# A change to a kernel

A Trainium2 kernel in raw Bass. Each change is traced through the code before it is run; then its result is given, and at the end why.

## The inputs

From the reference program:

~~~python
kernel_name = 'mk_macaron_d1_jaxref_r8_b4f904'
~~~

The reference program's inputs, by name, type and shape:

~~~text
L0_attn_u: float32 [8, 512, 128]
L0_attn_WA: float32 [128, 128]
L0_attn_WB: float32 [128, 128]
L0_attn_WAf: float32 [128, 128]
L0_attn_WBf: float32 [128, 128]
L0_attn_w1: float32 [1, 128]
L0_attn_w2: float32 [1, 128]
L0_attn_b: float32 [1]
L0_attn_Wc: float32 [1, 128]
L0_ffn_centroids: float32 [64, 128]
L0_ffn_expert_biases: float32 [64]
L0_ffn_Ws_up: float32 [128, 64]
L0_ffn_Ws_down: float32 [64, 128]
L0_ffn_W_up: float32 [64, 128, 64]
L0_ffn_W_down: float32 [64, 64, 128]
~~~

## The kernel

This version passes the check below. Parts that the changes do not touch are left out, as marked.

~~~python
from contextlib import ExitStack
import concourse.bass as bass
from concourse import mybir
B, T, D = 8, 512, 128
E, F, TOPK = 64, 64, 8
P = 128
NB = T // P
R = P // E
# ... lines 9 to 17 stand in the diff
NPIECE = 4
JP = NJ // NPIECE
LN_EPS = 1e-5
# ... lines 21 to 66 stand in the diff
def build(nc, x, ident_in, cent_t, ebias, ws_up, ws_down, w_up, w_down, wb, wb_t, wbf, wbf_t, w1, w2, b_in, out):
    fp32, fp32r = mybir.dt.float32, mybir.dt.float32r
    ALU, ACT, AX = mybir.AluOpType, mybir.ActivationFunctionType, mybir.AxisListType
    ctx = ExitStack()
    with ctx:
        def sb(name, shape, dt=fp32):
            return ctx.enter_context(nc.sbuf_tensor(name, shape, dt))
        def sem(name):
            return ctx.enter_context(nc.semaphore(name))
        wu_raw, wd_raw = sb("wu_raw", [P, NJ, P]), sb("wd_raw", [P, NJ, P])
        wu_hi, wu_lo = sb("wu_hi", [P, NJ, P], fp32r), sb("wu_lo", [P, NJ, P], fp32r)
        wd_hi, wd_lo = sb("wd_hi", [P, NJ, P], fp32r), sb("wd_lo", [P, NJ, P], fp32r)
        SU, SDL, SDH = 0, 3 * F, 3 * F + D
        CE = SDH + D
        A1, A2 = CE + E, CE + E + AW
        I1, I2 = A2 + AW, A2 + 2 * AW
        SW = I2 + AW
        sm_raw = sb("sm_raw", [P, SW])
        sm_hi, sm_lo = sb("sm_hi", [P, SW], fp32r), sb("sm_lo", [P, SW], fp32r)
        wb_sb, wbf_sb = sb("wb_sb", [P, P]), sb("wbf_sb", [P, P])
        ident = sb("ident", [P, P])
        bias_b = sb("bias_b", [P, E])
        b_col, b_half = sb("b_col", [P, 1]), sb("b_half", [P, 1])
        neg_half = sb("neg_half", [P, NB])
# ... lines 91 to 98 stand in the diff
        normed = [sb(f"normed{k}", [P, NB, D]) for k in range(3)]
        xu, t1 = sb("xu", [P, NB, D]), sb("t1", [P, NB, D])
        y_sb = sb("y_sb", [P, T])
        stats = [sb(f"stats{k}", [P, NB, 6]) for k in range(3)]
        mv = [sb(f"mv{k}", [P, NB, 2]) for k in range(3)]
        var_eps = [sb(f"var_eps{k}", [P, NB]) for k in range(3)]
        rstd = [sb(f"rstd{k}", [P, NB]) for k in range(3)]
        th, gamma = sb("th", [P, NB]), sb("gamma", [P, NB])
        u_hi, u_lo = sb("u_hi", [P, T + 2], fp32r), sb("u_lo", [P, T + 2], fp32r)
        e0_hi, e0_lo = sb("e0_hi", [P, P], fp32r), sb("e0_lo", [P, P], fp32r)
        e1_hi, e1_lo = sb("e1_hi", [P, P], fp32r), sb("e1_lo", [P, P], fp32r)
        sig, biased, taken = sb("sig", [P, NB, E]), sb("biased", [P, NB, E]), sb("taken", [P, NB, E])
        top = sb("top", [P, NB, TOPK])
# ... lines 112 to 118 stand in the diff
        side0_rows = side0.rearrange("p (n d) -> p n d", n=NB)
        small_in = [sem(f"small_in{i}") for i in range(3)]
        wu_in, wd_in = [sem(f"wu_in{i}") for i in range(NPIECE)], [sem(f"wd_in{i}") for i in range(NPIECE)]
        consts_set, v_done, sm_hi_done, sm_lo_done = (sem(s) for s in ("consts_set", "v_done", "sm_hi_done", "sm_lo_done"))
        v_copied, half_b_done = sem("v_copied"), sem("half_b_done")
        w_hi_done, w_lo_done = sem("w_hi_done"), sem("w_lo_done")
        up_done, silu_done, gate_done, hi_done = (sem(s) for s in ("up_done", "silu_done", "gate_done", "hi_done"))
        lo_done = [sem("lo_done_vector"), sem("lo_done_pool")]
        down_done, y_copied, y_turned = sem("down_done"), sem("y_copied"), sem("y_turned")
        x_in_done, x_res_done, out_stored = sem("x_in_done"), sem("x_res_done"), sem("out_stored")
        stat_done, mv_done = [sem(f"stat_done{k}") for k in range(3)], [sem(f"mv_done{k}") for k in range(3)]
        eps_done, rstd_done = [sem(f"eps_done{k}") for k in range(3)], [sem(f"rstd_done{k}") for k in range(3)]
        norm_done = [sem(f"norm_done{k}") for k in range(3)]
        def pair(name):
            return [sem(f"{name}{q}") for q in range(2)]
        x_turned, x_hi_done, x_lo_done, aff_done = pair("x_turned"), pair("x_hi_done"), pair("x_lo_done"), pair("aff_done")
        sig_done, bias_done, top_done, taken_done = pair("sig_done"), pair("bias_done"), pair("top_done"), pair("taken_done")
        sel_done, sum_done, sum_eps_done, inv_done = pair("sel_done"), pair("sum_done"), pair("sum_eps_done"), pair("inv_done")
        dup_done, cw_turned, cw_done = pair("dup_done"), pair("cw_turned"), pair("cw_done")
        x1_done, xu_done, u_turned, u_hi_done, u_lo_done = (sem(s) for s in ("x1_done", "xu_done", "u_turned", "u_hi_done", "u_lo_done"))
        att_done, tanh_done, gamma_done, t1_done = (sem(s) for s in ("att_done", "tanh_done", "gamma_done", "t1_done"))
        x2_done, kept_done, out_done = sem("x2_done"), sem("kept_done"), sem("out_done")
# ... lines 141 to 153 stand in the diff
            eng.wait_ge(s, value)
            eng.sem_inc(held, 1)
        def rows(ap, n):
            return ap[:, n * P:(n + 1) * P]
        block = ctx.enter_context(nc.Block())
        @block.sync
        def _(sp):
            def rows_of(dram, c):
                return dram[bass.ds(c, 1), :, :].rearrange("o (n p) d -> p (o n) d", p=P)
            def load_x(c, wait=True):
                if wait:
                    sp.wait_ge(norm_done[0], c)
                sp.dma_start(x_in[:, :, :], rows_of(x, c)).then_inc(x_in_done, 16)
            def load_res(c, wait=True):
                if wait:
                    sp.wait_ge(x1_done, c)
                sp.dma_start(x_res[:, :, :], rows_of(x, c)).then_inc(x_res_done, 16)
            def store(c):
                sp.wait_ge(out_done, c + 1)
                sp.dma_start(rows_of(out, c), out_sb[:, :, :]).then_inc(out_stored, 16)
            load_x(0, wait=False)
            sp.dma_start(sm_raw[:, CE:CE + E], cent_t).then_inc(small_in[0], 16)
            sp.dma_start(ident[:, :], ident_in).then_inc(small_in[0], 16)
            sp.dma_start(bias_b[:, :], ebias.partition_broadcast(P)).then_inc(small_in[0], 16)
            for i in range(NPIECE):
                js = slice(i * JP, (i + 1) * JP)
# ... lines 180 to 183 left out
            load_res(1)
            with sp.Fori(2, B - 1) as c:
                load_x(c + 1)
                store(c - 2)
                sp.wait_ge(out_stored, 16 * (c - 1))
                load_res(c)
            store(B - 3)
            sp.wait_ge(out_stored, 16 * (B - 2))
            load_res(B - 1)
            store(B - 2)
            store(B - 1)
            sp.wait_ge(out_stored, 16 * B)
        @block.gpsimd
        def _(pool):
            def rstd_of(k, c):
                hold(pool, mv_done[k], c + 1)
                nc.gpsimd.tensor_scalar_add(var_eps[k][:, :], mv[k][:, :, 1], LN_EPS).then_inc(eps_done[k], 1)
                pool.wait_ge(eps_done[k], c + 1)
                nc.gpsimd.tensor_tensor(rstd[k][:, :], var_eps[k][:, :], neg_half[:, :], ALU.pow).then_inc(rstd_done[k], 1)
            def spread(q, n):
                pool.wait_ge(inv_done[q], n + 1)
                nc.gpsimd.tensor_tensor(
# ... lines 206 to 224 stand in the diff
                    if ph.at.get("gamma") == t:
                        hold(pool, tanh_done, ph.mid + 1)
                        nc.gpsimd.tensor_scalar(gamma[:, :], th[:, :], 0.5, 0.5, ALU.mult, ALU.add).then_inc(gamma_done, 1)
                    if ph.at.get("keep") == t:
                        if ph.post is not None:
                            pool.wait_ge(out_done, ph.post + 1)
                        hold(pool, x2_done, ph.keep + 1)
                        nc.gpsimd.tensor_copy(x2_kept[:, :, :], x2[:, :, :]).then_inc(kept_done, 1)
                    if ph.at.get("cw") == t:
                        spread(1 - ph.q, ph.prep[0])
# ... lines 235 to 240 stand in the diff
        def _(act):
            def x_high(q, n):
                act.wait_ge(x_turned[q], n + 1)
# ... lines 244 to 274 stand in the diff
                nc.scalar.copy(e0_hi[:, 0:1], side1[:, 0:1])
                nc.scalar.copy(e1_hi[:, P - 1:P], side1[:, T - 1:T]).then_inc(u_hi_done, 1)
            def phase(ph):
# ... lines 278 to 289 stand in the diff
                        sigmoid(1 - ph.q, ph.prep[0])
                    if ph.at.get("cw_copy") == t:
                        cw_copy(1 - ph.q, ph.prep[0])
                    if ph.at.get("u_hi") == t:
                        u_high(ph.mid)
                    if ph.at.get("tanh") == t:
                        act.wait_ge(att_done, ph.mid + 1)
                        nc.scalar.activation(th[:, :].unsqueeze(2), att[:, :, D:D + 1], ACT.Tanh, bias=b_half[:, :],
                                             scale=0.5).then_inc(tanh_done, 1)
            def split_high(hi, raw, arrived, i):
                js = slice(i * JP, (i + 1) * JP)
                act.wait_ge(arrived[i], 16)
                nc.scalar.copy(hi[:, js, :], raw[:, js, :]).then_inc(w_hi_done, 1)
            act.dma_start(sm_raw[:, SU + F:SU + 2 * F], ws_up).then_inc(small_in[1], 16)
            act.dma_start(sm_raw[0:F, SDL:SDL + D], ws_down).then_inc(small_in[1], 16)
            act.dma_start(sm_raw[F:P, SDH:SDH + D], ws_down).then_inc(small_in[1], 16)
            act.dma_start(sm_raw[:, A1:A1 + D], wb_t).then_inc(small_in[1], 16)
            act.dma_start(sm_raw[:, A2:A2 + D], wbf_t).then_inc(small_in[1], 16)
            act.dma_start(sm_raw[:, I1:I1 + D], ident_in).then_inc(small_in[1], 16)
            act.dma_start(sm_raw[:, I2:I2 + D], ident_in).then_inc(small_in[1], 16)
            act.wait_ge(consts_set, 1)
            act.dma_start(sm_raw[:, I1 + D:I1 + D + 1], w1).then_inc(small_in[2], 16)
            act.dma_start(sm_raw[:, I2 + D:I2 + D + 1], w2).then_inc(small_in[2], 16)
            act.dma_start(wb_sb[:, :], wb).then_inc(small_in[2], 16)
            act.dma_start(wbf_sb[:, :], wbf).then_inc(small_in[2], 16)
            act.dma_start(b_col[:, :], b_in.partition_broadcast(P)).then_inc(small_in[2], 16)
            for i in range(NPIECE):
                js = slice(i * JP, (i + 1) * JP)
                act.dma_start(wd_raw[:, js, :], w_down[:, js, :]).then_inc(wd_in[i], 16)
            act.wait_ge(small_in[0], 48)
            nc.scalar.copy(sm_hi[:, CE:CE + E], sm_raw[:, CE:CE + E]).then_inc(sm_hi_done, 1)
            x_high(0, 0)
            sigmoid(0, 0)
            for i in range(NPIECE):
                split_high(wu_hi, wu_raw, wu_in, i)
            act.wait_ge(v_copied, 2)
            nc.scalar.copy(sm_hi[:, 0:CE], sm_raw[:, 0:CE])
# ... lines 327 to 360 stand in the diff
                for m in range(NB):
                    last = nc.vector.max(top[:, m, :], biased[:, m, :])
                last.then_inc(top_done[q], 1)
            def take_top(q, n):
                hold(dve, top_done[q], n + 1)
                for m in range(NB):
                    last = nc.vector.match_replace(taken[:, m, :], top[:, m, :], biased[:, m, :], TAKEN)
                last.then_inc(taken_done[q], 1)
            def select(q, n):
                dve.wait_ge(taken_done[q], n + 1)
                nc.vector.scalar_tensor_tensor(w_sel[:, :, :], taken[:, :, :], TAKEN, sig[:, :, :],
                                               ALU.is_equal, ALU.mult).then_inc(sel_done[q], 1)
            def sum_up(q, n):
                dve.wait_ge(sel_done[q], n + 1)
                nc.vector.reduce_sum(w_sum[:, :], w_sel[:, :, :], axis=AX.X).then_inc(sum_done[q], 1)
            def add_eps(q, n):
                dve.wait_ge(sum_done[q], n + 1)
                nc.vector.tensor_scalar_add(w_eps[:, :], w_sum[:, :], SUM_EPS).then_inc(sum_eps_done[q], 1)
            def invert(q, n):
# ... lines 380 to 395 stand in the diff
                dve.wait_ge(w_hi_done, n)
                nc.vector.tensor_tensor(lo[:, js, :], raw[:, js, :], hi[:, js, :].bitcast(fp32),
                                        ALU.subtract).then_inc(w_lo_done, 1)
            def u_low(c):
                dve.wait_ge(u_hi_done, c + 1)
                for lo, hi, a, b, s in ((u_lo, u_hi, 1, T, 1), (e0_lo, e0_hi, 0, 1, 0), (e1_lo, e1_hi, P - 1, P, T - 1)):
                    last = nc.vector.tensor_tensor(lo[:, a:b], side1[:, s:s + b - a], hi[:, a:b].bitcast(fp32), ALU.subtract)
                last.then_inc(u_lo_done, 1)
            def last_sum(p, c):
                dve.wait_ge(y_turned, p)
                dve.wait_ge(kept_done, c + 1)
                nc.vector.scalar_tensor_tensor(out_sb[:, :, :], side0_rows, 0.5, x2_kept[:, :, :],
                                               ALU.mult, ALU.add).then_inc(out_done, 1)
            def phase(ph):
                q = 1 - ph.q
# ... lines 411 to 431 stand in the diff
                            step(q, n)
                    if ph.at.get("x1") == t:
                        dve.wait_ge(y_turned, ph.p)
# ... lines 435 to 461 stand in the diff
            nc.vector.memset(sm_raw[:, SU + 2 * F:SU + 3 * F], 0.0)
            nc.vector.memset(sm_raw[F:P, SDL:SDL + D], 0.0)
            nc.vector.memset(sm_raw[0:F, SDH:SDH + D], 0.0)
            nc.vector.memset(sm_raw[:, I1 + D:I1 + AW], 0.0)
            nc.vector.memset(sm_raw[:, I2 + D:I2 + AW], 0.0)
            for edge in (u_hi, u_lo):
                nc.vector.memset(edge[:, 0:1].bitcast(fp32), 0.0)
                nc.vector.memset(edge[:, T:T + 2].bitcast(fp32), 0.0)
            for edge in (e0_hi, e0_lo, e1_hi, e1_lo):
                last = nc.vector.memset(edge[:, :].bitcast(fp32), 0.0)
            last.then_inc(consts_set, 1)
# ... lines 473 to 478 stand in the diff
            x_low(0, 0)
            add_bias(0, 0)
            find_top(0, 0)
            take_top(0, 0)
            select(0, 0)
# ... lines 484 to 489 stand in the diff
            nc.vector.tensor_scalar_mul(b_half[:, :], b_col[:, :], 0.5).then_inc(half_b_done, 1)
            dve.wait_ge(v_done, 1)
            nc.vector.tensor_copy(sm_raw[:, A1 + D:A1 + AW], side0[:, 256:258]).then_inc(v_copied, 1)
            nc.vector.tensor_copy(sm_raw[:, A2 + D:A2 + AW], side0[:, 258:260]).then_inc(v_copied, 1)
            dve.wait_ge(sm_hi_done, 2)
            nc.vector.tensor_tensor(sm_lo[:, 0:CE], sm_raw[:, 0:CE], sm_hi[:, 0:CE].bitcast(fp32), ALU.subtract)
            nc.vector.tensor_tensor(sm_lo[:, A1:SW], sm_raw[:, A1:SW], sm_hi[:, A1:SW].bitcast(fp32),
                                    ALU.subtract).then_inc(sm_lo_done, 1)
            over_phases(dve, phase)
            dve.wait_ge(out_stored, 16 * (B - 1))
            last_sum(2 * B, B - 1)
        @block.tensor
        def _(pe):
            def split_product(o, a, b, start, stop):
                nc.tensor.matmul(o, a[0], b[0], start=start, stop=False)
                nc.tensor.matmul(o, a[0], b[1], start=False, stop=False)
                return nc.tensor.matmul(o, a[1], b[0], start=False, stop=stop)
            def small(a, b):
                return sm_hi[:, a:b], sm_lo[:, a:b]
            def turn(dst, src):
                for n in range(NB):
                    last = nc.tensor.transpose(rows(dst, n), src(n), ident[:, :])
                return last
            def turn_x(q, n, k, c):
                pe.wait_ge(norm_done[k], c + 1)
                turn(side1, lambda m: normed[k][:, m, :]).then_inc(x_turned[q], 1)
# ... lines 516 to 527 stand in the diff
            def attention(c):
                pe.wait_ge(u_lo_done, c + 1)
                for m in range(NB):
                    o, a = att[:, m, 0:AW], m * P
                    edge = m in (0, NB - 1)
                    split_product(o, (u_hi[:, a:a + P], u_lo[:, a:a + P]), small(A1, A1 + AW), True, False)
                    last = split_product(o, (u_hi[:, a + 1:a + 1 + P], u_lo[:, a + 1:a + 1 + P]),
                                         small(A2, A2 + AW), False, not edge)
                    if m == 0:
                        last = split_product(o, (e0_hi[:, :], e0_lo[:, :]), small(I1, I1 + AW), False, True)
                    if m == NB - 1:
# ... lines 539 to 545 stand in the diff
                    for h in range(2):
                        s, a = SU + F * (1 - h), h * HT
                        last = split_product(o[:, 0:HT], small(s, s + P), (x_hi[q][:, a:a + HT], x_lo[q][:, a:a + HT]), h == 0, h == 1)
# ... lines 549 to 567 stand in the diff
                q = 1 - ph.q
# ... lines 569 to 617 stand in the diff
            for t in range(SLOTS - LAG, NT):
                down_product(Phase(2 * B - 1, 1, {}), t)
            pe.wait_ge(out_done, B - 1)
            turn_y(2 * B)
def kernel(L0_attn_u, L0_attn_WA, L0_attn_WB, L0_attn_WAf, L0_attn_WBf, L0_attn_w1, L0_attn_w2, L0_attn_b, L0_attn_Wc,
           L0_ffn_centroids, L0_ffn_expert_biases, L0_ffn_Ws_up, L0_ffn_Ws_down, L0_ffn_W_up, L0_ffn_W_down):
    import numpy as np
    import concourse.bacc as bacc
    from concourse.bass_utils import run_bass_kernel_spmd
    def lay(a):
        return np.ascontiguousarray(a)
    WB, WBf = np.asarray(L0_attn_WB), np.asarray(L0_attn_WBf)
    w_up = np.asarray(L0_ffn_W_up).reshape(E, D, NJ, R).transpose(1, 2, 0, 3).reshape(D, NJ, P)
    w_down = np.asarray(L0_ffn_W_down).reshape(E, NJ, R, D).transpose(0, 2, 1, 3).reshape(P, NJ, D)
    arrays = {
        "x": lay(L0_attn_u), "ident": np.eye(P, dtype=np.float32), "cent_t": lay(np.asarray(L0_ffn_centroids).T),
        "ebias": lay(L0_ffn_expert_biases), "ws_up": lay(L0_ffn_Ws_up), "ws_down": lay(L0_ffn_Ws_down),
        "w_up": lay(w_up), "w_down": lay(w_down), "wb": lay(WB), "wb_t": lay(WB.T), "wbf": lay(WBf), "wbf_t": lay(WBf.T),
        "w1": lay(np.asarray(L0_attn_w1).reshape(D, 1)), "w2": lay(np.asarray(L0_attn_w2).reshape(D, 1)),
        "b": lay(L0_attn_b),
    }
    nc = bacc.Bacc("TRN2", target_bir_lowering=False, num_devices=1)
    args = [nc.dram_tensor(f"in_{k}", a.shape, mybir.dt.from_np(a.dtype), kind="ExternalInput").ap() for k, a in arrays.items()]
    out = nc.dram_tensor("out_0", (B, T, D), mybir.dt.float32, kind="ExternalOutput").ap()
    build(nc, *args, out)
    r = run_bass_kernel_spmd(nc, [{f"in_{k}": a for k, a in arrays.items()}], core_ids=[0])
    return r.results[0]["out_0"]
~~~

## The check

Each version is built for the chip and then run in the instruction-level simulator with its race detector on. The run must end, and the outputs must be finite and agree with the reference within bounds. A version can fail by a data race, a semaphore race, a deadlock, NaN or inf, wrong values, a read of memory that it has not written, or a refusal by the build. The simulator fills memory that was never written with NaN and refuses most reads of bytes that still belong to an earlier tile. The race detector takes semaphore waits and drains, with what follows from them, as order. Queue order serves between TensorE's matmuls and transposes, except in the row-tile case below; on another engine it does not order a compute instruction's write after an earlier compute instruction's read, whatever the distance. It also counts as data races, when nothing orders them, two engines on one PSUM bank and 32-partition quadrant, reads included; two matmuls from different row tiles of one tiling mode into one bank and quadrant; and two Pool instructions in which different Q7 cores both read or both write the same 16 partitions, the cores being counted from each operand's start partition. A wait on an engine's compute instruction covers its earlier compute instructions. Most reads of SBUF or PSUM bytes last written under another tensor's name are refused, padding included.

## Change 1, to the kernel above

~~~diff
--- before.py
+++ after.py
@@ -9,9 +9,11 @@
 NJ = F // R
 NT = NJ + 1
 HT = T // 2
-SLOTS = NT + 1
-RING = 4
-LAG = 5
+RING = 5
+SLOTS = -(-NT // RING) * RING
+LAG = RING + 1
+GRING = LAG + 1
+ORING = 4
 NLOW = (NT // 2 + 1, NT // 2)
 AW = D + 2
 AS = 256
@@ -21,46 +23,46 @@
 SUM_EPS = 1e-8
 TAKEN = -3.0e38
 class Phase:
-    def __init__(self, p, q, at, prep=None, norm0=None, mid=None, norm2=None, keep=None, post=None, first=False):
+    def __init__(self, p, q, at, prep=None, norm0=None, mid=None, norm2=None, keep=None, post=None, first=False, use=None):
         self.p, self.q, self.at, self.first = p, q, at, first
+        self.use = p // 2 if isinstance(p, int) else use
+        self.steady_a, self.steady_b = prep is not None and post is not None, prep is not None and mid is not None and norm2 is None
         self.prep, self.norm0, self.mid, self.norm2, self.keep, self.post = prep, norm0, mid, norm2, keep, post
 PREP = ("x_t", "x_hi", "x_lo", "aff", "sig", "bias", "max", "take", "gate", "sum", "eps", "inv", "cw", "cw_t", "cw_copy")
-MID = ("y_t", "x1", "u_stat", "u_aggr", "u_rstd", "u_norm", "xu", "u_t", "u_hi", "u_lo",
+MID = ("y_t", "x1", "stat1", "aggr1", "rstd1", "norm1", "xu", "u_t", "u_hi", "u_lo",
        "attn", "tanh", "gamma", "t1", "x2")
-def slots(names, tiles):
-    return dict(zip(names, tiles))
-AT_FIRST = {
-    **slots(("stat0", "aggr0", "rstd0", "norm0"), (1, 3, 4, 6)),
-    **slots(PREP, (9, 10, 11, 14, 15, 16, 17, 18, 19, 20, 21, 22, 23, 26, 27)),
+NORM0, NORM2 = ("stat0", "aggr0", "rstd0", "norm0"), ("stat2", "aggr2", "rstd2", "norm2")
+def places(names, at):
+    return dict(zip(names, at))
+AT_FIRST = places(PREP, (2, 3, 4, 8, 9, 10, 12, 14, 16, 18, 20, 21, 22, 25, 26))
+AT_MID_PREP = {
+    "y": 3,
+    **places(MID, (5, 6, (7, 8), 9, 9, (10, 11), 12, 13, 14, 14, 16, 17, 17, 17, (18, 19))),
+    **places(NORM2, ((20, 20), 21, 21, (22, 22))),
+    **places(PREP, (24, 24, 25, 27, 28, 28, 29, 29, 30, 30, 31, 31, 31, 33, 34)),
 }
-AT_MID_PREP = {
-    "y": 5,
-    **slots(MID, (6, 7, 8, 9, 9, 10, 11, 12, 13, 14, 15, 16, 16, 17, 17)),
-    **slots(("stat2", "aggr2", "rstd2", "norm2"), (18, 19, 19, 20)),
-    **slots(PREP, (22, 23, 23, 25, 26, 26, 27, 27, 28, 28, 29, 29, 29, 31, 32)),
-}
-AT_SECOND = {**AT_MID_PREP, "keep": 24, **slots(("stat0", "aggr0", "rstd0", "norm0"), (24, 25, 30, 32))}
+AT_SECOND = {**AT_MID_PREP, "keep": 24, **places(NORM0, ((0, 2), 3, 3, (4, 5)))}
 AT_STEADY_A = {
-    "y": 5, "aggr2": 0, "rstd2": 1, "norm2": 3, "y_t": 6, "out": 7,
-    **slots(PREP, (8, 9, 10, 13, 14, 15, 16, 17, 18, 19, 20, 21, 21, 24, 25)),
-    "keep": 11, **slots(("stat0", "aggr0", "rstd0", "norm0"), (23, 25, 26, 29)),
+    "y": 3, "y_t": 6, "out": 8, **places(NORM2[1:], (0, 1, (2, 4))),
+    **places(PREP, (7, 8, 10, 13, 14, 16, 18, 20, 22, 24, 26, 27, 28, 31, 32)),
+    "keep": 11, **places(NORM0, ((12, 14), 16, 17, (28, 30))),
 }
 AT_STEADY_B = {
-    "y": 5,
-    **slots(PREP, (1, 2, 3, 6, 7, 8, 9, 10, 11, 12, 14, 15, 15, 18, 19)),
-    **slots(MID, (12, 13, 14, 16, 17, 19, 20, 22, 23, 24, 27, 28, 28, 29, 31)),
-    "stat2": 33,
+    "y": 3,
+    **places(PREP, (1, 2, 4, 8, 9, 10, 14, 15, 17, 19, 20, 21, 22, 25, 26)),
+    **places(MID, (6, 8, (10, 12), 13, 14, (16, 18), 19, 21, 22, 24, 28, 29, 30, 30, (32, 33))),
+    "stat2": (34, 34),
 }
-AT_LAST = {"y": 5, "y_t": 6, "out": 7, "keep": 9}
+AT_LAST = {"y": 3, "y_t": 6, "out": 8, "keep": 9}
 def over_phases(eng, phase):
-    phase(Phase(0, 0, AT_FIRST, norm0=1, prep=(0, 0, 1), first=True))
+    phase(Phase(0, 0, AT_FIRST, prep=(0, 0, 1), first=True))
     phase(Phase(1, 1, AT_SECOND, mid=0, norm2=0, prep=(1, 2, 0), keep=0, norm0=2))
     phase(Phase(2, 0, AT_STEADY_B, prep=(1, 0, 2), mid=1))
     with eng.Fori(2, B - 1) as c:
-        phase(Phase(2 * c - 1, 1, AT_STEADY_A, norm2=c - 1, post=c - 2, prep=(c, 2, c - 1), keep=c - 1, norm0=c + 1))
-        phase(Phase(2 * c, 0, AT_STEADY_B, prep=(c, 0, c + 1), mid=c))
+        phase(Phase(2 * c - 1, 1, AT_STEADY_A, norm2=c - 1, post=c - 2, prep=(c, 2, c - 1), keep=c - 1, norm0=c + 1, use=c - 1))
+        phase(Phase(2 * c, 0, AT_STEADY_B, prep=(c, 0, c + 1), mid=c, use=c))
     c = B - 1
-    at = {k: v for k, v in AT_STEADY_A.items() if k not in ("stat0", "aggr0", "rstd0", "norm0")}
+    at = {k: v for k, v in AT_STEADY_A.items() if k not in NORM0}
     phase(Phase(2 * c - 1, 1, at, norm2=c - 1, post=c - 2, prep=(c, 2, c - 1), keep=c - 1))
     phase(Phase(2 * c, 0, AT_MID_PREP, mid=c, norm2=c, prep=(c, 2, c)))
     phase(Phase(2 * c + 1, 1, AT_LAST, post=c - 1, keep=c))
@@ -91,8 +93,8 @@
         x_hi = [sb(f"x_hi{q}", [P, T], fp32r) for q in range(2)]
         x_lo = [sb(f"x_lo{q}", [P, T], fp32r) for q in range(2)]
         cw = [sb(f"cw{q}", [P, T]) for q in range(2)]
-        gated = sb("gated", [P, RING // 2, T])
-        g_hi, g_lo = sb("g_hi", [P, RING, T], fp32r), sb("g_lo", [P, RING, T], fp32r)
+        gated = sb("gated", [P, ORING, T])
+        g_hi, g_lo = sb("g_hi", [P, GRING, T], fp32r), sb("g_lo", [P, GRING, T], fp32r)
         x_in, x_res = sb("x_in", [P, NB, D]), sb("x_res", [P, NB, D])
         x1, x2, x2_kept = sb("x1", [P, NB, D]), sb("x2", [P, NB, D]), sb("x2_kept", [P, NB, D])
         out_sb = sb("out_sb", [P, NB, D])
@@ -112,7 +114,7 @@
         w_sel, w_dup = sb("w_sel", [P, NB, E]), sb("w_dup", [P, NB, E, R])
         w_sum, w_eps, w_inv = sb("w_sum", [P, NB]), sb("w_eps", [P, NB]), sb("w_inv", [P, NB])
         up = [ctx.enter_context(nc.psum_tensor(f"up{i}", [P, T], fp32)) for i in range(RING)]
-        y_ps = [ctx.enter_context(nc.psum_tensor(f"y{q}", [P, T], fp32)) for q in range(2)]
+        y_ps = ctx.enter_context(nc.psum_tensor("y_ps", [P, T], fp32))
         side = ctx.enter_context(nc.psum_tensor("side", [P, 2 * T], fp32))
         side0, side1 = side[:, 0:T], side[:, T:2 * T]
         att = side[:, :].rearrange("p (n c) -> p n c", c=AS)
@@ -141,13 +143,15 @@
         held, power_set = sem("held"), sem("power_set")
         norm_from = [x_in, x1, x2]
         norm_from_done = [None, x1_done, x2_done]
-        def ring(q, t):
-            return (SLOTS * q + t) % RING
-        def before(q, t):
-            return (0, q, t) if t >= 0 else (1, 1 - q, t + SLOTS)
+        def before(t):
+            return (0, t) if t >= 0 else (1, t + SLOTS)
         def low_count(ph, t):
-            back, _, t = before(ph.q, t)
+            back, t = before(t)
             return NLOW[t % 2] * (ph.p - back) + t // 2 + 1
+        def halves(ph, name, t):
+            at = ph.at.get(name, ())
+            blocks = [n for h, a in enumerate(at) if a == t for n in range(h * NB // 2, (h + 1) * NB // 2)]
+            return blocks, bool(blocks) and blocks[-1] == NB - 1
         def width(t):
             return T if t < NJ else HT
         def hold(eng, s, value):
@@ -206,19 +210,17 @@
                     w_dup[:, :, :, :], w_sel[:, :, :].unsqueeze(3).to_broadcast([P, NB, E, R]),
                     w_inv[:, :].unsqueeze(2).unsqueeze(3).to_broadcast([P, NB, E, R]), ALU.mult).then_inc(dup_done[q], 1)
             def low_part(ph, t):
-                i = ring(ph.q, t)
+                i = t % GRING
                 pool.wait_ge(hi_done, NT * ph.p + t + 1)
-                nc.gpsimd.tensor_tensor(g_lo[:, i, :], gated[:, i // 2, :], g_hi[:, i, :].bitcast(fp32),
+                nc.gpsimd.tensor_tensor(g_lo[:, i, :], gated[:, t // 2 % ORING, :], g_hi[:, i, :].bitcast(fp32),
                                         ALU.subtract).then_inc(lo_done[1], 1)
             def phase(ph):
                 for t in range(SLOTS):
-                    if (t - 1) % 2 and t > 0:
+                    if (t - 1) % 2 and 0 < t <= NT:
                         low_part(ph, t - 1)
-                    for k, c in ((0, ph.norm0), (2, ph.norm2)):
+                    for k, c in ((0, ph.norm0), (1, ph.mid), (2, ph.norm2)):
                         if ph.at.get(f"rstd{k}") == t:
                             rstd_of(k, c)
-                    if ph.at.get("u_rstd") == t:
-                        rstd_of(1, ph.mid)
                     if ph.at.get("xu") == t:
                         pool.wait_ge(norm_done[1], ph.mid + 1)
                         nc.gpsimd.tensor_tensor(xu[:, :, :], x1[:, :, :], normed[1][:, :, :], ALU.add).then_inc(xu_done, 1)
@@ -235,6 +237,7 @@
             nc.gpsimd.memset(neg_half[:, :], -0.5).then_inc(power_set, 1)
             pool.wait_ge(power_set, 1)
             rstd_of(0, 0)
+            rstd_of(0, 1)
             spread(0, 0)
             over_phases(pool, phase)
         @block.scalar
@@ -244,31 +247,27 @@
                 nc.scalar.copy(x_hi[q][:, :], side1).then_inc(x_hi_done[q], 1)
             def sigmoid(q, n):
                 act.wait_ge(aff_done[q], n + 1)
-                nc.scalar.activation(sig[:, :, :], side0[:, 0:NB * E].rearrange("p (n e) -> p n e", n=NB),
+                nc.scalar.activation(sig[:, :, :], side1[:, 0:NB * E].rearrange("p (n e) -> p n e", n=NB),
                                      ACT.Sigmoid).then_inc(sig_done[q], 1)
             def cw_copy(q, n):
                 act.wait_ge(cw_turned[q], n + 1)
-                nc.scalar.copy(cw[q][:, :], side1).then_inc(cw_done[q], 1)
-            def down_count(ph, t):
-                return NT * ph.p + t + 1 if t >= 0 else NT * ph.p + min(t + 2, 0)
+                nc.scalar.copy(cw[q][:, :], side0).then_inc(cw_done[q], 1)
             def silu(ph, t):
-                q, i, w = ph.q, ring(ph.q, t), width(t)
+                i, w = t % RING, width(t)
                 act.wait_ge(up_done, NT * ph.p + t + 1)
                 nc.scalar.activation(up[i][:, 0:w], up[i][:, 0:w], ACT.Silu).then_inc(silu_done, 1)
             def high_part(ph, t):
-                i, w = ring(ph.q, t), width(t)
+                w = width(t)
                 if t < NJ:
                     act.wait_ge(gate_done, NJ * ph.p + t + 1)
                 else:
                     act.wait_ge(silu_done, NT * ph.p + t + 1)
-                if not (ph.first and t < RING):
-                    act.wait_ge(down_done, down_count(ph, t - RING))
-                src = gated[:, i // 2, 0:w] if t % 2 else up[i][:, 0:w]
-                nc.scalar.copy(g_hi[:, i, 0:w], src).then_inc(hi_done, 1)
-            def y_copy(p, q):
+                src = gated[:, t // 2 % ORING, 0:w] if t % 2 else up[t % RING][:, 0:w]
+                nc.scalar.copy(g_hi[:, t % GRING, 0:w], src).then_inc(hi_done, 1)
+            def y_copy(p):
                 act.wait_ge(down_done, NT * p)
                 act.wait_ge(y_turned, p - 1)
-                nc.scalar.copy(y_sb[:, :], y_ps[q][:, :]).then_inc(y_copied, 1)
+                nc.scalar.copy(y_sb[:, :], y_ps[:, :]).then_inc(y_copied, 1)
             def u_high(c):
                 act.wait_ge(u_turned, c + 1)
                 nc.scalar.copy(u_hi[:, 1:T], side1[:, 1:T])
@@ -278,12 +277,12 @@
                 for t in range(SLOTS):
                     if t < NT:
                         silu(ph, t)
-                    if t > 0:
+                    if 0 < t <= NT:
                         high_part(ph, t - 1)
-                    if ph.first and t % JP == 2 and t < NJ:
+                    if ph.first and t % JP == 1 and t < NJ:
                         split_high(wd_hi, wd_raw, wd_in, t // JP)
                     if ph.at.get("y") == t:
-                        y_copy(ph.p, 1 - ph.q)
+                        y_copy(ph.p)
                     if ph.at.get("x_hi") == t:
                         x_high(1 - ph.q, ph.prep[0])
                     if ph.at.get("sig") == t:
@@ -327,34 +326,36 @@
             nc.scalar.copy(sm_hi[:, A1:SW], sm_raw[:, A1:SW]).then_inc(sm_hi_done, 1)
             cw_copy(0, 0)
             over_phases(act, phase)
-            y_copy(2 * B, 1)
+            y_copy(2 * B)
         @block.vector
         def _(dve):
-            def stat(k, c):
+            def stat(k, c, blocks=range(NB), last=True):
                 if k == 0:
                     dve.wait_ge(x_in_done, 16 * (c + 1))
                 else:
                     dve.wait_ge(norm_from_done[k], c + 1)
-                for n in range(NB):
-                    last = nc.vector.bn_stats(stats[k][:, n, :], norm_from[k][:, n, :])
-                last.then_inc(stat_done[k], 1)
+                for n in blocks:
+                    made = nc.vector.bn_stats(stats[k][:, n, :], norm_from[k][:, n, :])
+                if last:
+                    made.then_inc(stat_done[k], 1)
             def aggr(k, c):
                 hold(dve, stat_done[k], c + 1)
                 for n in range(NB):
                     last = nc.vector.bn_aggr(mv[k][:, n, :], stats[k][:, n, :])
                 last.then_inc(mv_done[k], 1)
-            def norm(k, c):
+            def norm(k, c, blocks=range(NB), last=True):
                 dve.wait_ge(rstd_done[k], c + 1)
-                for n in range(NB):
-                    last = nc.vector.tensor_scalar(normed[k][:, n, :], norm_from[k][:, n, :], mv[k][:, n, 0:1],
+                for n in blocks:
+                    made = nc.vector.tensor_scalar(normed[k][:, n, :], norm_from[k][:, n, :], mv[k][:, n, 0:1],
                                                    rstd[k][:, n:n + 1], ALU.subtract, ALU.mult)
-                last.then_inc(norm_done[k], 1)
+                if last:
+                    made.then_inc(norm_done[k], 1)
             def x_low(q, n):
                 dve.wait_ge(x_hi_done[q], n + 1)
                 nc.vector.tensor_tensor(x_lo[q][:, :], side1, x_hi[q][:, :].bitcast(fp32), ALU.subtract).then_inc(x_lo_done[q], 1)
             def add_bias(q, n):
                 dve.wait_ge(sig_done[q], n + 1)
-                nc.vector.tensor_tensor(biased[:, :, :], side0[:, 0:NB * E].rearrange("p (n e) -> p n e", n=NB),
+                nc.vector.tensor_tensor(biased[:, :, :], side1[:, 0:NB * E].rearrange("p (n e) -> p n e", n=NB),
                                         bias_b[:, :].unsqueeze(1).to_broadcast([P, NB, E]), ALU.add).then_inc(bias_done[q], 1)
             def find_top(q, n):
                 hold(dve, bias_done[q], n + 1)
@@ -380,16 +381,14 @@
                 dve.wait_ge(sum_eps_done[q], n + 1)
                 nc.vector.reciprocal(w_inv[:, :], w_eps[:, :]).then_inc(inv_done[q], 1)
             def gate(ph, t):
-                i = ring(ph.q, t)
+                i = t % RING
                 dve.wait_ge(silu_done, NT * ph.p + t + 1)
-                if t % 2 and not (ph.first and t < RING):
-                    dve.wait_ge(lo_done[1], low_count(ph, t - RING))
-                nc.vector.tensor_tensor(gated[:, i // 2, :] if t % 2 else up[i][:, :], up[i][:, :], cw[ph.q][:, :],
+                nc.vector.tensor_tensor(gated[:, t // 2 % ORING, :] if t % 2 else up[i][:, :], up[i][:, :], cw[ph.q][:, :],
                                         ALU.mult).then_inc(gate_done, 1)
             def low_part(ph, t):
-                i, w = ring(ph.q, t), width(t)
+                i, w = t % GRING, width(t)
                 dve.wait_ge(hi_done, NT * ph.p + t + 1)
-                nc.vector.tensor_tensor(g_lo[:, i, 0:w], up[i][:, 0:w], g_hi[:, i, 0:w].bitcast(fp32),
+                nc.vector.tensor_tensor(g_lo[:, i, 0:w], up[t % RING][:, 0:w], g_hi[:, i, 0:w].bitcast(fp32),
                                         ALU.subtract).then_inc(lo_done[0], 1)
             def split_low(lo, raw, hi, i, n):
                 js = slice(i * JP, (i + 1) * JP)
@@ -411,21 +410,22 @@
                 n = ph.prep[0] if ph.prep else None
                 for t in range(SLOTS):
                     if t == 0:
-                        use = ph.p // 2 if isinstance(ph.p, int) else (ph.p - ph.q) // 2
-                        dve.wait_ge(cw_done[ph.q], use + 1)
+                        dve.wait_ge(cw_done[ph.q], ph.use + 1)
                     if t < NJ:
                         gate(ph, t)
-                    if t % 2:
+                    if t % 2 and t <= NT:
                         low_part(ph, t - 1)
-                    if ph.first and t % JP == 3 and t < NJ:
+                    if ph.first and t % JP == 2 and t < NJ:
                         split_low(wd_lo, wd_raw, wd_hi, t // JP, NPIECE + t // JP + 1)
-                    for k, c in ((0, ph.norm0), (2, ph.norm2 if ph.norm2 is not None else ph.mid)):
-                        if ph.at.get(f"stat{k}") == t:
-                            stat(k, c)
+                    for k, c in ((0, ph.norm0), (1, ph.mid), (2, ph.norm2 if ph.norm2 is not None else ph.mid)):
+                        blocks, last = halves(ph, f"stat{k}", t)
+                        if blocks:
+                            stat(k, c, blocks, last)
                         if ph.at.get(f"aggr{k}") == t:
                             aggr(k, c)
-                        if ph.at.get(f"norm{k}") == t:
-                            norm(k, c)
+                        blocks, last = halves(ph, f"norm{k}", t)
+                        if blocks:
+                            norm(k, c, blocks, last)
                     for name, step in (("x_lo", x_low), ("bias", add_bias), ("max", find_top), ("take", take_top),
                                        ("gate", select), ("sum", sum_up), ("eps", add_eps), ("inv", invert)):
                         if ph.at.get(name) == t:
@@ -435,27 +435,23 @@
                         dve.wait_ge(x_res_done, 16 * (ph.mid + 1))
                         nc.vector.scalar_tensor_tensor(x1[:, :, :], side0_rows, 0.5, x_res[:, :, :],
                                                        ALU.mult, ALU.add).then_inc(x1_done, 1)
-                    if ph.at.get("u_stat") == t:
-                        stat(1, ph.mid)
-                    if ph.at.get("u_aggr") == t:
-                        aggr(1, ph.mid)
-                    if ph.at.get("u_norm") == t:
-                        norm(1, ph.mid)
                     if ph.at.get("u_lo") == t:
                         u_low(ph.mid)
                     if ph.at.get("t1") == t:
                         dve.wait_ge(tanh_done, ph.mid + 1)
                         nc.vector.tensor_tensor(t1[:, :, :], att[:, :, 0:D], normed[1][:, :, :],
                                                 ALU.subtract).then_inc(t1_done, 1)
-                    if ph.at.get("x2") == t:
+                    blocks, last = halves(ph, "x2", t)
+                    if blocks:
                         dve.wait_ge(t1_done, ph.mid + 1)
                         dve.wait_ge(gamma_done, ph.mid + 1)
                         dve.wait_ge(xu_done, ph.mid + 1)
                         dve.wait_ge(kept_done, ph.mid)
-                        for m in range(NB):
-                            last = nc.vector.scalar_tensor_tensor(x2[:, m, :], t1[:, m, :], gamma[:, m:m + 1], xu[:, m, :],
+                        for m in blocks:
+                            made = nc.vector.scalar_tensor_tensor(x2[:, m, :], t1[:, m, :], gamma[:, m:m + 1], xu[:, m, :],
                                                                   ALU.mult, ALU.add)
-                        last.then_inc(x2_done, 1)
+                        if last:
+                            made.then_inc(x2_done, 1)
                     if ph.at.get("out") == t:
                         last_sum(ph.p, ph.post)
             nc.vector.memset(sm_raw[:, SU:SU + F], 0.0)
@@ -473,6 +469,8 @@
             stat(0, 0)
             aggr(0, 0)
             norm(0, 0)
+            stat(0, 1)
+            aggr(0, 1)
             dve.wait_ge(sm_hi_done, 1)
             nc.vector.tensor_tensor(sm_lo[:, CE:CE + E], sm_raw[:, CE:CE + E], sm_hi[:, CE:CE + E].bitcast(fp32),
                                     ALU.subtract).then_inc(sm_lo_done, 1)
@@ -484,6 +482,8 @@
             sum_up(0, 0)
             add_eps(0, 0)
             invert(0, 0)
+            dve.wait_ge(x_turned[0], 1)
+            norm(0, 1)
             for i in range(NPIECE):
                 split_low(wu_lo, wu_raw, wu_hi, i, i + 1)
             dve.wait_ge(small_in[2], 80)
@@ -516,12 +516,12 @@
             def affinities(q, n):
                 pe.wait_ge(x_lo_done[q], n + 1)
                 for m in range(NB):
-                    last = split_product(side0[:, m * E:(m + 1) * E], (rows(x_hi[q], m), rows(x_lo[q], m)),
+                    last = split_product(side1[:, m * E:(m + 1) * E], (rows(x_hi[q], m), rows(x_lo[q], m)),
                                          small(CE, CE + E), True, True)
                 last.then_inc(aff_done[q], 1)
             def turn_cw(q, n):
                 pe.wait_ge(dup_done[q], n + 1)
-                turn(side1, lambda m: w_dup[:, m, :, :].rearrange("p e r -> p (e r)")).then_inc(cw_turned[q], 1)
+                turn(side0, lambda m: w_dup[:, m, :, :].rearrange("p e r -> p (e r)")).then_inc(cw_turned[q], 1)
             def turn_y(p):
                 pe.wait_ge(y_copied, p)
                 turn(side0, lambda m: rows(y_sb, m)).then_inc(y_turned, 1)
@@ -539,7 +539,7 @@
                         last = split_product(o, (e1_hi[:, :], e1_lo[:, :]), small(I2, I2 + AW), False, True)
                 last.then_inc(att_done, 1)
             def up_product(ph, t):
-                q, o = ph.q, up[ring(ph.q, t)]
+                q, o = ph.q, up[t % RING]
                 if t < NJ:
                     last = split_product(o[:, :], (wu_hi[:, t, :], wu_lo[:, t, :]), (x_hi[q][:, :], x_lo[q][:, :]), True, True)
                 else:
@@ -549,19 +549,20 @@
                 last.then_inc(up_done, 1)
             def down_product(ph, t):
                 pe.wait_ge(lo_done[t % 2], low_count(ph, t))
-                _, q, t = before(ph.q, t)
-                i, w = ring(q, t), width(t)
+                t = before(t)[1]
+                i, w = t % GRING, width(t)
                 g = (g_hi[:, i, 0:w], g_lo[:, i, 0:w])
                 if t < NJ:
-                    last = split_product(y_ps[q][:, :], (wd_hi[:, t, :], wd_lo[:, t, :]), g, t == 0, False)
+                    last = split_product(y_ps[:, :], (wd_hi[:, t, :], wd_lo[:, t, :]), g, t == 0, False)
                 else:
                     for h in range(2):
                         s, a = (SDL, SDH)[h], h * HT
-                        last = split_product(y_ps[q][:, a:a + HT], small(s, s + D), g, False, h == 1)
+                        last = split_product(y_ps[:, a:a + HT], small(s, s + D), g, False, h == 1)
                 last.then_inc(down_done, 1)
             def free_bank(ph, t):
-                if before(ph.q, t)[2] % 2:
-                    pe.wait_ge(gate_done, NJ * ph.p + t + 1 if t >= 0 else NJ * ph.p + t + 2)
+                back, tile = before(t)
+                if tile % 2:
+                    pe.wait_ge(gate_done, NJ * (ph.p - back) + tile + 1)
                 else:
                     pe.wait_ge(lo_done[0], low_count(ph, t))
             def phase(ph):
@@ -569,49 +570,51 @@
                 for t in range(SLOTS):
                     if ph.first and t % JP == LAG and t < NJ:
                         pe.wait_ge(w_lo_done, NPIECE + t // JP + 1)
-                    if t != LAG - 1 and not (ph.first and t < LAG):
+                    if before(t - LAG)[1] < NT and not (ph.first and t < LAG):
+                        if t == LAG:
+                            pe.wait_ge(y_copied, ph.p)
                         down_product(ph, t - LAG)
                     if ph.first and t < NJ and t % JP == 0:
                         pe.wait_ge(w_lo_done, t // JP + 1)
                     if t == 0:
-                        use = ph.p // 2 if isinstance(ph.p, int) else (ph.p - ph.q) // 2
-                        pe.wait_ge(x_lo_done[ph.q], use + 1)
-                    if t != RING - 1 and t < NT and not (ph.first and t < RING):
+                        pe.wait_ge(x_lo_done[ph.q], ph.use + 1)
+                    if t < NT and before(t - RING)[1] < NT and not (ph.first and t < RING):
                         free_bank(ph, t - RING)
                     if t < NT:
                         up_product(ph, t)
                     if ph.at.get("x_t") == t:
-                        if ph.mid is None or ph.norm2 is None:
-                            prev = ph.prep[0] if ph.q else ph.prep[0]
-                            pe.wait_ge(cw_done[ph.q], (prev if ph.q else prev) + (0 if ph.q else 1))
                         turn_x(q, *ph.prep)
                     if ph.at.get("aff") == t:
-                        if ph.post is not None:
-                            pe.wait_ge(out_done, ph.post + 1)
                         affinities(q, ph.prep[0])
                     if ph.at.get("y_t") == t:
-                        if ph.mid is not None and ph.norm2 is None:
-                            pe.wait_ge(bias_done[q], ph.prep[0] + 1)
+                        if ph.steady_a:
+                            pe.wait_ge(t1_done, ph.norm2 + 1)
+                        else:
+                            pe.wait_ge(cw_done[ph.q], ph.use + 1)
                         turn_y(ph.p)
                     if ph.at.get("cw_t") == t:
+                        if ph.steady_a:
+                            pe.wait_ge(out_done, ph.post + 1)
+                        if ph.first:
+                            pe.wait_ge(cw_done[0], 1)
                         turn_cw(q, ph.prep[0])
                     if ph.at.get("u_t") == t:
-                        if ph.norm2 is None:
-                            pe.wait_ge(cw_done[q], ph.prep[0] + 1)
-                        else:
-                            pe.wait_ge(cw_done[ph.q], ph.p // 2 + 1)
+                        if ph.steady_b:
+                            pe.wait_ge(bias_done[q], ph.prep[0] + 1)
                         pe.wait_ge(norm_done[1], ph.mid + 1)
                         turn(side1, lambda m: normed[1][:, m, :]).then_inc(u_turned, 1)
                     if ph.at.get("attn") == t:
+                        if ph.steady_b:
+                            pe.wait_ge(cw_done[q], ph.prep[0] + 1)
                         attention(ph.mid)
             pe.wait_ge(small_in[0], 48)
             turn_x(0, 0, 0, 0)
             pe.wait_ge(sm_lo_done, 1)
             affinities(0, 0)
             pe.wait_ge(small_in[2], 80)
-            pe.wait_ge(bias_done[0], 1)
             nc.tensor.matmul(side0[:, 256:258], wb_sb[:, :], sm_raw[:, I1 + D:I1 + AW], start=True, stop=True)
             nc.tensor.matmul(side0[:, 258:260], wbf_sb[:, :], sm_raw[:, I2 + D:I2 + AW], start=True, stop=True).then_inc(v_done, 1)
+            pe.wait_ge(v_copied, 2)
             turn_cw(0, 0)
             pe.wait_ge(sm_lo_done, 2)
             over_phases(pe, phase)
~~~

### Trace

1. The diff, hunk by hunk.
- Constants: RING=5, SLOTS=ceil(33/5)*5=35, LAG=6, GRING=7, ORING=4 (NJ=32, NT=33).
- Phase gains `use`, `steady_a` and `steady_b`. Slot tables are redone; stats, norm and x2 get half positions. Phase 0 loses norm0.
- `gated` has 4 slots, `g_hi`/`g_lo` 7. PSUM has `up` x5, one `y_ps` and `side` of 2 banks.
- `ring` goes; `before` changes and `halves` is new.
- Pool: new indices, slot limits, `rstd_of(0, 1)` in setup.
- ACT: sigmoid reads side1, cw_copy reads side0, the `down_done` wait in `high_part` goes.
- DVE: half blocks, add_bias on side1, the `lo_done[1]` wait in `gate` goes, setup gains stat/aggr/norm of (0, 1).
- PE: affinities on side1, turn_cw on side0, new waits on y_copied, t1_done, cw_done, bias_done and v_copied.

2. Space. PSUM: 5+1+2 = 8 banks, exactly full. SBUF per partition: weights 6*16384=98304; sm 3*1032*4=12384; x_hi/x_lo/cw 12288; gated 8192; g_hi/g_lo 28672; the ten [P,NB,D] buffers from x_in to normed, xu and t1 are 6 singles plus 3 plus 2, so 22528; y_sb 2048; u and e 6160; the rest about 9 KB. The sum is near 199.5 KB against about 212992 bytes. It fits with more than 5 KiB spare.

3. Do ring indices match across phases? Position t in the next phase is t+35. 35%5=0 and 35%7=0, and 16 odd tiles fill 4 `gated` slots evenly. Positions 33 and 34 hold no tile. ACT and DVE stop at `t <= NT`; tile 32 is finished at slot 33. The low counts are 17 even and 16 odd per phase, as in NLOW.

4. `g_hi` reuse without the `down_done` wait. `high_part(t)` follows silu(t), which follows `up_done`(t). PE issues up(t) at slot t, after down(t-6) in that slot and down(t-7) in slot t-1. Waiting on up_done covers the earlier PE work. Wrap: tile 1 replaces tile 29, whose down runs at slot 0; tile 4 replaces tile 32, whose down runs at slot 3. `g_lo` follows `hi_done`, so it is ordered likewise. Closed.

5. `gated` reuse without the lo wait. Tile 9 replaces tile 1. PE at slot 9 has already waited `lo_done[1]` for tile 1 in down(1) at slot 7. Wrap: tile 7 replaces tile 31, whose down is at slot 2. Tile 5 replaces tile 29, down at slot 0. gate(t) waits silu(t), behind up(t). Closed.

6. `up` reuse. free_bank runs for t=0,1,2 with tiles 30,31,32: `lo_done[0]` 17(p-1)+16, `gate_done` 32(p-1)+32, `lo_done[0]` 17(p-1)+17. At t=3 and 4 it is skipped. Bank 3 last held tile 28, whose low part down(28) awaited at slot 34. Bank 4 last held tile 29, whose low part, behind its gate, down(29) awaited at slot 0. Both are ordered.

7. Single `y_ps`. Phase p runs downs 29..32 of p-1 at slots 0..3, skips slots 4 and 5, and at slot 6 executes `pe.wait_ge(y_copied, ph.p)` before tile 0. ACT's y_copy at slot 3 waits `down_done` 33p, which slot 3 of PE supplies before up(3). Phase 0 waits for 0. The tail, range(29,33), completes 528 = 33*16. No cycle and no bank clash.

8. Setup. stat(0,1) overwrites stats[0]; norm(0,0) before it waited rstd, hence aggr(0,0). aggr(0,1) overwrites mv[0] read by norm(0,0): `hold(dve, stat_done...)` for 2 covers the earlier DVE work. rstd is rewritten after mv_done 2, also covered. norm(0,1) writes normed[0] after `x_turned[0]` 1. Pool issues rstd_of(0,1) before spread, so there is no stall. The issue of load_x(1) lies in left-out lines; the visible `load_x` needs only norm_done[0] 1. Phase 0's turn_x with c=1 finds norm_done[0]=2.

9. side0 and side1 in setup. The v matmuls write side0 while sigmoid and add_bias use side1, a different bank. turn_cw(0,0) waits v_copied 2. Phase 0's x_t at slot 2 overwrites side1: v_copied comes after add_bias on DVE, and add_bias waited for sigmoid. Its cw_t waits `cw_done[0]` 1. Ordered.

10. Phase 1. y_t waits cw_done[1] 1. u_t writes side1 behind norm_done[1], which follows add_bias(1,0). attention waits u_lo_done, covering the x1 read of side0 and the u reads of side1. x_t at 24 waits norm_done[2], after t1. cw_t at 33 follows dup, inv, t1.

11. Steady B, p=2, c=1. x_t at 1: the previous turn_cw waited dup, behind add_bias. y_t waits cw_done[0] use+1=2. x1 reads side0 at 8; cw_t at 25 is behind inv at DVE slot 21, after x1. u_t waits `bias_done[q]` 2. attention waits `cw_done[q]` 2 before it overwrites side0. Steady A: y_t waits t1_done norm2+1, x_t waits norm_done[2] after t1, cw_t waits out_done post+1. In the loop, use=c-1 for q=1 and c for q=0; the copies carry n=c-1 and n=c. Phases 13, 14 and 15 give uses 6, 7, 7. Phase 15 has no prep, so y_t waits cw_done[1] 8, supplied by phase 14.

12. Halves. `(18, 19)` gives blocks 0,1 then 2,3, and the increment comes only with block 3, covering the rest. `(34, 34)` gives all four at once. Does x2 in B overwrite values norm2 still reads? It waits t1_done, a later DVE instruction than that norm, and kept_done mid covers the Pool copy. The PREP and MID tables all have 15 entries for 15 names.

13. Cycles by slot. PE slot t needs DVE at most through the start of slot t-4, so a wait is safe if its source has the same or an earlier slot. Tight pairs: aggr2 21, rstd2 21, norm2 22; u_hi 14, u_lo 14, attn 16; tanh 17, gamma 17, t1 17; inv 31, cw 31, cw_t 33, cw_copy 34. In A: aggr2 0, rstd2 1, norm2 2 and 4, x_t 7. All run forward.

14. Weights in phase 0. ACT splits at 1, 9, 17, 25, DVE at 2, 10, 18, 26; PE waits at 6, 14, 22, 30 for w_lo_done 5..8, just before tiles 0, 8, 16, 24. Ordered.

15. Operands: Pool touches only SBUF; DVE and ACT write PSUM in fp32. The riskiest new access is the g_hi overwrite, closed by `act.wait_ge(up_done, NT * ph.p + t + 1)` behind PE's queue order. No fault was found; the forecast is a pass, with residual risk in the dense side-bank schedule.

Verdict before the run: it passes the check (chance of passing: 87 in 100).

### Result

The version failed with a data race.

~~~text
RaceCondition: Single-core race (core 0)
READ(g_hi) without proper synchronization with prior op WRITE(g_hi) which is Activation instruction #94, but this READ is only synchronized with Activation instructions through #92.
Prior Instruction I-740 : ACT TensorCopy wait:S[gate_done]>=30 out=[dt.float32r@g_hi_set+512:[[3584, 128], [1, 512]]] in=[dt.float32@gated_set+1024:[[2048, 128], [1, 512]]]  update:S[hi_done]++1
Current Instruction I-3842 :  PE Matmult wait:S[lo_done_vector]>=15 out=[dt.float32@y_ps_set:[[512, 128], [1, 512]]] in=[dt.float32r@g_hi_set+512:[[3584, 128], [1, 512]], dt.float32r@wd_hi_set+3712:[[4096, 128], [1, 128]]] start_tensor_calc=False stop_tensor_calc=False tile_size=(128, 128) tile_position=(0, 0) 
~~~

## Trying a fix

The read lies at g_hi+512, ring slot 1, beside wd_hi+3712, so it is tile 29 (29*128=3712; 29%7=1). I-740 is ACT's high part of tile 29, after gate_done 30. Tile 29's low part is Pool's and raises lo_done[1], yet PE waits lo_done_vector>=15. In `down_product` the position is -6: `low_count` converts it to tile 29 and returns 15, but `lo_done[t % 2]` takes parity from the unconverted position. SLOTS was 34, which preserved parity; the change makes it 35, so all four wrapped tiles, 29 to 32, choose the wrong semaphore. The repair must select the semaphore by tile, which also restores the order that g_hi, gated and bank reuse lean on. `free_bank` already converts first, and 35 slots keep the rings aligned, so only this wait needs mending.

~~~diff
--- before.py
+++ after.py
@@ -549,5 +549,5 @@
                 last.then_inc(up_done, 1)
             def down_product(ph, t):
-                pe.wait_ge(lo_done[t % 2], low_count(ph, t))
+                pe.wait_ge(lo_done[before(t)[1] % 2], low_count(ph, t))
                 t = before(t)[1]
                 i, w = t % GRING, width(t)
~~~

Tile 29 now waits lo_done[1] for 16(p-1)+15, raised behind hi_done of that tile; tiles 30, 31 and 32 wait 17(p-1)+16, 16(p-1)+16 and 17(p-1)+17 on their own producers. These come from slots 30 to 33 of the previous phase, so no cycle appears. No space or count changes. The remaining risk is a second race in the rearranged side banks or setup, which the early stop would have hidden. Chance of passing: 82 in 100.

The patched version passed the check.

The run confirms that choosing by wrapped tile orders every read, and that the patched version has no other race and no hang in the simulator; the patched version was not run on a chip. The patch cures the fault and gives nothing up. The cause's "restores the order that g_hi, gated and bank reuse lean on" is too wide: g_hi overwrites are held by `up_done` and PE's queue, and bank 4 by DVE, which gates tile 29 before tile 28's low part.

## Why change 1 failed

The rule comes from the code and the message: a wait must count an increment that comes after the producer's write, here that of the tile's own low part, unless other waits already give that order. Before the change `SLOTS` was NT + 1 = 34, so adding it to a negative position left `t % 2` unchanged.

A chip is harmed too. The Trainium skill's architecture page has engines synchronise only through semaphores, so the matmul may read stale `g_hi`, and `g_lo` likewise.

The trace in hindsight. Steps 5 and 6 relied on `lo_done[t % 2]` for wrapped tiles without evaluating it. Step 3 checked ring indices and counts for the 35-slot shift, not this parity. Step 6 claimed that "down(29) awaited at slot 0" its low part; -6 % 2 = 0 shows the wrong semaphore. Its bank 4 is ordered all the same, since DVE's gate of tile 29 precedes its low part of tile 28. Step 5 built its wrap orderings on the same claim. In phase 1 they hold all the same, since slot 1 waits `lo_done[1]` for 16, which covers Pool's low parts of tiles 29 and 31. Step 4 did not: its order of overwrite after read holds through `up_done` and PE's queue order, but it says nothing of the read after the write, which is the race.

Steps 7 and 13 also ruled out a cycle wrongly. By arithmetic, not run: in phase 2, slot 1, t = -5 (tile 30) waits `lo_done[1]` for 17 + 16 = 33. Pool has made 32 by then, and the 33rd needs tile 1's up product, which PE issues after this wait. The failing version would hang there; the patched version waits `lo_done[0]` instead.

Step 2 wrote "ten" for eleven [P,NB,D] buffers, though its 22528 bytes are right.

To carry over. When a change alters a period such as `SLOTS`, evaluate every remainder, such as `t % 2`, on a still unwrapped negative index against its value for the wrapped tile. Compare both the semaphore chosen and its count with the tile's producer.
